# A change to a kernel

A Trainium2 kernel in raw Bass. Each change is traced through the code before it is run; then its result is given, and at the end why.

## The inputs

From the reference program:

~~~python
kernel_name = 'mk_gps_d1_gnn_r8_0aa927'
~~~

The reference program's inputs, by name, type and shape:

~~~text
x: float32 [6250, 256]
src: int32 [200000]
dst: int32 [200000]
L0_gnn_W: float32 [256, 256]
L0_gnn_attn_fc: float32 [4, 128]
L0_gnn_ln_gamma: float32 [256]
L0_gnn_ln_beta: float32 [256]
L0_gnn_ffn_w: float32 [256, 256]
L0_gnn_ffn_b: float32 [256]
L0_mix_Wqkv: float32 [768, 256]
L0_mix_bqkv: float32 [768]
L0_mix_Wproj: float32 [256, 256]
L0_mix_bproj: float32 [256]
L0_mix_temperature: float32 [1, 8, 1, 1]
L0_ffn_gamma: float32 [256]
L0_ffn_beta: float32 [256]
L0_ffn_Wr: float32 [256, 8]
L0_ffn_br: float32 [8]
L0_ffn_W1: float32 [8, 256, 512]
L0_ffn_b1: float32 [8, 512]
L0_ffn_W2: float32 [8, 512, 256]
L0_ffn_b2: float32 [8, 256]
~~~

## The kernel

This version passes the check below. Parts that the changes do not touch are left out, as marked.

~~~python
import math
from contextlib import ExitStack
import numpy as np
import concourse.bass as bass
from concourse import mybir
F32 = mybir.dt.float32
I32 = mybir.dt.int32
BF16 = mybir.dt.bfloat16
ALU = mybir.AluOpType
ACT = mybir.ActivationFunctionType
AX = mybir.AxisListType
P = 128
N = 6250
C = 256
E = 200000
NT = -(-N // P)
NP = NT * P
LAST = N - (NT - 1) * P
GH, GD = 4, 64
TW = C + GH
MH, MD = 8, 32
V1 = MD + 1
XD = MD + MD // 2
PAIRS = MH // 2
KVW = 2 * XD + 2 * V1
MAIN = MD // 2 * MD
TAIL = MD // 2 + MD + 1
FCH = MAIN // P
HEAD2 = 64
XE, HID = 8, 512
GT = 7
NG = NT // GT
TOK = GT * P
SEQ = 11
KEYS = 1 << SEQ
LEVELS = SEQ + 7
ROWBITS = 13
KEYTOP = 0x08000000
PADKEY = KEYTOP | ((1 << ROWBITS) - 1) << ROWBITS
EP = 125
EF = E // EP
U = 4
GE = U * P
NGR = -(-E // GE)
STEPS = -(-(NGR + NT - 1) // 4) * 4
LAPS = STEPS // 4
AGT = STEPS - NGR + 1
PLAN = 512
BIG = float(2.0 ** 100)
ROOM = 30800
SWAP1, SWAP2 = 32, 38
LATE = 5
LN_EPS = 1e-5
SCALE = float(MD) ** 0.25
# ... lines 55 to 57 left out
class At:
    def __init__(self, lap, slot, per):
        self.lap, self.slot, self.per = lap, slot, per
    @property
    def n(self):
        return self.lap * self.per + self.slot
    def __add__(self, d):
        s = self.slot + d
        return At(self.lap + s // self.per, s % self.per, self.per)
    def fixed(self):
        return isinstance(self.lap, int)
    def inside(self, end):
        return not self.fixed() or self.n < end
    def after(self, n):
        return not self.fixed() or self.n >= n
class Order:
    def __init__(self, engine, sem, idle=None):
        self.engine, self.sem, self.idle, self.count = engine, sem, idle, 0
    def mark(self, instruction):
        instruction.then_inc(self.sem, 1)
        self.count = self.count + 1
    def settle(self, alone=True):
        self.engine.wait_ge(self.sem, self.count)
        if self.idle is not None and alone:
            self.engine.sem_inc(self.idle, 1)
    def then(self, instruction, alone=True):
        self.mark(instruction)
        self.settle(alone)
    def laps(self, lap, base, per):
        self.count = base + lap * per
def build(nc, t):
    ctx = ExitStack()
    with ctx:
        _build(nc, t, ctx)
def _build(nc, t, ctx):
    def sb(name, shape, dt=F32):
        return ctx.enter_context(nc.sbuf_tensor(name, shape, dt))
    def sem(name):
        return ctx.enter_context(nc.semaphore(name))
    def over(ap, pattern, offset=0):
        return bass.AP(ap.tensor, ap.offset + offset, [list(ap.ap[0])] + [list(x) for x in pattern])
    table = nc.dram_tensor("table", [NP, TW], F32).ap()
    q_dram = nc.dram_tensor("q_dram", [NP, MH * XD], F32).ap()
    kv_dram = nc.dram_tensor("kv_dram", [NP, PAIRS, KVW], F32).ap()
    mix_dram = nc.dram_tensor("mix_dram", [NP, C], F32).ap()
    sorted_dram = nc.dram_tensor("sorted_dram", [P * KEYS // GE, GE], I32).ap()
    ident = sb("ident", [P, P])
    agg = sb("agg", [P, AGT, TW])
    sd_tab = sb("sd_tab", [P, NT, 2 * GH])
    row_tab = sb("row_tab", [P, NT, 2 * GH])
# ... lines 108 to 111 left out
    OHT = sb("OHT", [P, 4, U, P], BF16)
# ... lines 113 to 128 left out
    def carve(*shape, at=None):
# ... lines 130 to 139 left out
        elif len(shape) == 4:
            v = v.rearrange("p (a b c d) -> p a b c d", a=shape[0], b=shape[1], c=shape[2])
        return v
    key = [carve(KEYS), carve(KEYS)]
    flip = carve(8)
# ... lines 145 to 159 left out
    kvs = carve(2, PAIRS, KVW)
    whs = carve(2, TW)
    small = carve(2, 48)
    half = carve(2 * MH)
# ... lines 164 to 171 left out
    G = carve(4, U, TW)
    Gw = carve(2, U, TW)
    OH = carve(4, U, P)
    eb = carve(2, 3, U * GH)
    feat = carve(2, 2, MAIN)
    feat_tail = carve(2, 2, HEAD2)
# ... lines 178 to 220 left out
    pbank = [ctx.enter_context(nc.psum_tensor(f"bank{i}", [P, 512], F32)) for i in range(8)]
# ... lines 222 to 259 left out
    oht_copied = sem("oht_copied")
    s_made = sem("s_made")
    z_done = sem("z_done")
    w_done = sem("w_done")
    gw_done = sem("gw_done")
    agg_made = sem("agg_made")
    agg_added = sem("agg_added")
    unit_loaded = [sem(f"unit_loaded{i}") for i in range(4)]
    feat_done = sem("feat_done")
# ... lines 269 to 287 left out
    s_w4 = sem("s_w4")
    s_wb = sem("s_wb")
    s_w4e = sem("s_w4e")
    g_loaded = sem("g_loaded")
    x4_loaded = sem("x4_loaded")
    var_ready = sem("var_ready")
    rstd_ready = sem("rstd_ready")
    tr_ready = sem("tr_ready")
    tr_made = sem("tr_made")
    tr_copied = sem("tr_copied")
    ff_made = sem("ff_made")
    ff_copied = sem("ff_copied")
    logt_made = sem("logt_made")
    log_copied = sem("log_copied")
    log_made = sem("log_made")
    rexp_ask = sem("rexp_ask")
    rexp_done = sem("rexp_done")
    eps_ask = sem("eps_ask")
    eps_done = sem("eps_done")
    h_made = sem("h_made")
    h_copied = sem("h_copied")
    ye_made = sem("ye_made")
    ye_done = sem("ye_done")
    out_ready = sem("out_ready")
    out_stored = sem("out_stored")
    out_last = sem("out_last")
    x4_ask = sem("x4_ask")
    kv_parts = sem("kv_parts")
    wfull_ready = sem("wfull_ready")
    wt_made = sem("wt_made")
    wt_copied = sem("wt_copied")
    b2_made = sem("b2_made")
    b2_done = sem("b2_done")
    KL = -(-NT // 4)
    LAPS_K = PAIRS * KL
    assert NT % 4 == 1 and LAPS_K + NT < LAPS - 1
    def alone(engine, s, value):
        engine.wait_ge(s, value)
        engine.sem_inc(idle, 1)
    block = ctx.enter_context(nc.Block())
    @block.sync
    def _(sp):
        sp.wait_ge(s_vconst, 1)
        sp.dma_start(key[0][0:EP, 0:EF].bitcast(I32), t["src"].rearrange("(p f) -> p f", p=EP)).then_inc(s_edges_in, 16)
        sp.dma_start(key[1][0:EP, 0:EF].bitcast(I32), t["dst"].rearrange("(p f) -> p f", p=EP)).then_inc(s_edges_in, 16)
        def store_tile(a):
            rows = bass.ds(a.n * P, P)
            sp.wait_ge(proj_copied, a.n + 1)
            sp.dma_start(table[rows, :], whs[:, a.slot, :]).then_inc(st_out[a.slot], 16)
            sp.wait_ge(qkn_done, a.n + 1)
            sp.dma_start(q_dram[rows, :], qs[:, a.slot, :]).then_inc(st_out[a.slot], 16)
            sp.dma_start(kv_dram[rows, :, :], kvs[:, a.slot, :, :]).then_inc(st_out[a.slot], 16)
        def stores(first, end):
            with sp.Fori(first // 2, end // 2) as i:
                store_tile(At(i, 0, 2))
                store_tile(At(i, 1, 2))
        swaps = [0]
        def swap(bit):
            swaps[0] += 1
            sp.wait_ge(s_swap_ask, swaps[0])
            w = 32 << (bit - 5)
            for p0 in range(0, P, 2 * w):
                sp.dma_start(key[1][p0:p0 + w, :], key[0][p0 + w:p0 + 2 * w, :]).then_inc(s_swap, 16)
                sp.dma_start(key[1][p0 + w:p0 + 2 * w, :], key[0][p0:p0 + w, :]).then_inc(s_swap, 16)
        store_tile(At(0, 0, 2))
        store_tile(At(0, 1, 2))
        stores(2, SWAP1)
        swap(5)
        stores(SWAP1, SWAP2)
        swap(6)
        swap(5)
        stores(SWAP2, NT - 1)
        store_tile(At(NT // 2, 0, 2))
        sp.wait_ge(s_sorted, 1)
        sp.dma_start(sorted_dram.rearrange("(p g) e -> p (g e)", p=P), key[0][:, :].bitcast(I32)).then_inc(s_sorted_out, 16)
        sp.wait_ge(s_sorted_out, 16)
        sp.dma_start(firsts[0:1, :].bitcast(I32), sorted_dram[0:NGR, 0:1].rearrange("g e -> e g"), allow_slow_non_contiguous=True).then_inc(s_firsts, 16)
        for i in range(2):
            sp.wait_ge(st_out[i], 48 * ((NT + 1 - i) // 2))
        sp.wait_ge(s_plan, 1)
        sp.dma_start(w_proj[:, :, :], t["WprojT"].rearrange("(c p) n -> p c n", p=P)).then_inc(s_w3, 16)
        def load_k(pair, j, s):
            if isinstance(j, int) and j == 0:
                if pair:
                    sp.wait_ge(kv_parts, NT * pair)
            else:
                sp.wait_ge(kv_parts, NT * pair + 4 * j + s - 3)
            sp.dma_start(unit_in[:, s, :], kv_dram[bass.ds((4 * j + s) * P, P), pair, :]).then_inc(unit_loaded[s], 16)
        def load_q(q, s):
            if isinstance(q, int) and q == 0:
                sp.wait_ge(kv_parts, NT * PAIRS)
            else:
                sp.wait_ge(feat_done, 3 * (NT * PAIRS + 4 * q + s - 3))
            sp.dma_start(unit_in[:, s, 0:2 * XD], q_dram[bass.ds(q * P, P), s * 2 * XD:(s + 1) * 2 * XD]).then_inc(unit_loaded[s], 16)
        def store_mix(q):
            sp.wait_ge(mix_copied, q + 1)
            sp.dma_start(mix_dram[bass.ds(q * P, P), :], mixo[:, :]).then_inc(mix_stored, 16)
# ... lines 385 to 413 left out
        def loads(a):
            g = a.n
            rows = bass.ds(g * TOK, TOK)
            if a.after(1):
                sp.wait_ge(b2_done, GT * g)
            sp.dma_start(gb[:, :, :], table[rows, 0:C].rearrange("(a p) n -> p a n", p=P)).then_inc(g_loaded, 16)
# ... lines 420 to 433 left out
        def store_out(a):
            sp.wait_ge(out_ready, a.n + 1)
            sp.dma_start(t["out"][bass.ds(a.n * TOK, TOK), :].rearrange("(a p) n -> p a n", p=P), ga[a.slot][:, :, :]).then_inc(out_stored, 16)
# ... lines 437 to 447 left out
    def _(pool):
# ... lines 449 to 490 left out
        for h in range(GH):
            for part, col in ((1, h), (0, GH + h)):
                pool.dma_start(a_blk[GD * (h % 2):GD * (h % 2) + GD, h // 2, col:col + 1],
                               t["attn_fc"][h, part * GD:(part + 1) * GD].rearrange("(n a) -> n a", a=1), allow_slow_non_contiguous=True).then_inc(s_w, 16)
                n += 1
        pool.wait_ge(s_w, 16 * n)
        o.then(pool.tensor_scalar(fac[:, 0:MH], fac[:, 0:MH], SCALE * SCALE, None, ALU.mult))
        o.then(pool.memset(fac[:, MH:2 * MH], SCALE))
        def normalise_x(a):
            s = a.slot
            v = small[:, s, :]
            alone(pool, stats_done, a.n + 1)
            o.then(pool.tensor_scalar(v[:, 2:3], v[:, 1:2], 1.0 / C, LN_EPS, ALU.mult, ALU.add), alone=False)
            o.then(pool.tensor_tensor(v[:, 3:4], v[:, 2:3], half[:, 0:1], ALU.pow))
            if a.after(2):
                alone(pool, xt_made, a.n - 1)
            pool.tensor_scalar(xn[:, s, :], xb[:, s, :], v[:, 0:1], v[:, 3:4], ALU.add, ALU.mult).then_inc(xn_done, 1)
        def normalise_qk(a):
            s = a.slot
# ... lines 510 to 513 left out
            while w > 1:
                o.then(pool.tensor_tensor(q3[:, :, 0:w], q3[:, :, 0:w], q3[:, :, w:2 * w], ALU.add), alone=False)
                w //= 2
            r = v[:, 16:32]
            o.then(pool.tensor_tensor(r, q3[:, :, 0], q3[:, :, 1], ALU.add))
            o.mark(pool.tensor_scalar(r[:, 0:MH], r[:, 0:MH], SCALE * SCALE, 1e-24, ALU.mult, ALU.max))
            o.mark(pool.tensor_scalar(r[:, MH:2 * MH], r[:, MH:2 * MH], 1e-24, None, ALU.max))
            o.settle()
            o.then(pool.tensor_tensor(v[:, 32:48], r, half[:, :], ALU.pow), alone=False)
            o.then(pool.tensor_tensor(r, v[:, 32:48], fac[:, :], ALU.mult), alone=False)
            if a.after(2):
                pool.wait_ge(st_out[s], 48 * (a.lap))
            rb = r.unsqueeze(2).to_broadcast([P, 2 * MH, MD])
            q2 = qs[:, s, :].rearrange("p (h d) -> p h d", d=XD)
            k2 = over(kvs[:, s, 0, :], [[KVW, PAIRS], [XD, 2], [1, MD]])
# ... lines 529 to 539 left out
        def tile1(a):
            if a.inside(NT - 2):
                normalise_x(a + 2)
            normalise_qk(a)
        PER = 15
# ... lines 545 to 566 left out
        def take_index(k):
            if k.after(4):
                alone(pool, gathered[k.slot], 16 * U * k.lap)
            pool.tensor_copy(ixbuf[:, k.slot, :].bitcast(I32), col_step[:, bass.ds(k.n, 1), :].rearrange("p a u -> p (a u)")).then_inc(idx_ready, 1)
        def gather(k):
            if (k + 1).inside(STEPS):
                take_index(k + 1)
            if k.after(4):
                pool.wait_ge(gw_done, k.n - 3)
            alone(pool, idx_ready, k.n + 1)
            for u in range(U):
                pool.indirect_dma_start(G[:, k.slot, u, :], None, table,
                                        bass.IndirectOffsetOnAxis(ap=ixbuf[:, k.slot, u:u + 1].bitcast(I32), axis=0)
                                        ).then_inc(gathered[k.slot], 16)
# ... lines 581 to 596 left out
    def _(act):
# ... lines 598 to 600 left out
        def load_x(a):
            if a.after(2):
                act.wait_ge(xn_done, a.n - 1)
            if a.fixed() and a.n == NT - 1:
                act.dma_start(xb[0:LAST, a.slot, :], t["x"][(NT - 1) * P:N, :]).then_inc(x_loaded[a.slot], 16)
            else:
                act.dma_start(xb[:, a.slot, :], t["x"][bass.ds(a.n * P, P), :]).then_inc(x_loaded[a.slot], 16)
        def stats(a):
            s = a.slot
            act.wait_ge(x_loaded[s], 16 * (a.lap + 1))
            if a.after(2):
                act.wait_ge(xn_done, a.n - 1)
            o.then(act.activation(junk[:, 0, :], xb[:, s, :], ACT.Copy, scale=-1.0 / C, accum_out=small[:, s, 0:1]))
            act.activation(junk[:, 1, :], xb[:, s, :], ACT.Square, bias=small[:, s, 0:1],
                           accum_out=small[:, s, 1:2]).then_inc(stats_done, 1)
            act.wait_ge(stats_done, a.n + 1)
        def copy_xt(a):
            s = a.slot
            act.wait_ge(xt_made, a.n + 1)
            if a.after(2):
                act.wait_ge(proj_made, a.n - 1)
            act.activation(xnT[:, s, :, :].rearrange("p c n -> p (c n)"), pbank[0 + s][:, 0:2 * P], ACT.Copy).then_inc(xt_copied, 1)
        def copy_proj(a):
            s = a.slot
            act.wait_ge(proj_made, a.n + 1)
            if a.after(2):
                act.wait_ge(qkn_done, a.n - 1)
                act.wait_ge(st_out[s], 48 * a.lap)
            o.mark(act.activation(qk[:, s, :], pbank[2 + s][:, :], ACT.Copy))
            o.mark(act.activation(sq[:, s, :], pbank[2 + s][:, :], ACT.Square))
            o.mark(act.activation(kvs[:, s, :, 2 * XD:KVW], pbank[4 + s][:, 0:MH * V1].rearrange("p (a e) -> p a e", a=PAIRS), ACT.Copy))
            o.mark(act.activation(whs[:, s, :], pbank[6 + s][:, 0:TW], ACT.Copy))
            o.mark(act.activation(sd_tab[:, bass.ds(a.n, 1), :].rearrange("p a n -> p (a n)"), pbank[6 + s][:, C:WIDTH1], ACT.Copy))
            o.settle()
            act.sem_inc(proj_copied, 1)
        def tile1(a):
            if a.inside(NT - 3):
                load_x(a + 3)
            if a.inside(NT - 2):
                stats(a + 2)
            if a.inside(NT - 1):
                copy_xt(a + 1)
            copy_proj(a)
        PER = 6
        act.wait_ge(s_const, 2)
        load_x(At(0, 0, 2))
        load_x(At(0, 1, 2))
        stats(At(0, 0, 2))
        stats(At(0, 1, 2))
        load_x(At(1, 0, 2))
        copy_xt(At(0, 0, 2))
        tile1(At(0, 0, 2))
        tile1(At(0, 1, 2))
        base = o.count
        with act.Fori(1, NT // 2 - 2) as i:
            o.laps(i - 1, base, 2 * PER)
            tile1(At(i, 0, 2))
            tile1(At(i, 1, 2))
        o.count = base + 2 * PER * (NT // 2 - 3)
        for n in range(NT - 5, NT):
            tile1(At(n // 2, n % 2, 2))
        act.wait_ge(s_plan, 1)
        act.wait_ge(s_rowtab, 1)
        def copy_oht(k):
            s = k.slot
            if k.after(4):
                act.wait_ge(s_made, k.n - 3)
            i = act.value_load(istep[0:1, bass.ds(k.n, 1)], min_val=0, max_val=AGT - 1)
            o.mark(act.activation(rowt[:, s, :], row_pl[:, bass.ds(i, 1), :, :].rearrange("p a b n -> p (a b n)"), ACT.Copy))
            act.wait_ge(oht_made, k.n + 1)
            o.mark(act.activation(OHT[:, s, :, :].rearrange("p u n -> p (u n)"), pbank[0][:, :], ACT.Copy))
            o.settle()
            act.sem_inc(oht_copied, 1)
        def exps(k):
            act.wait_ge(z_done, k.n + 1)
            if k.after(2):
                act.wait_ge(agg_made, k.n - 1)
            act.activation(Gw[:, k.slot % 2, :, C:TW], eb[:, k.slot % 2, 2, :].rearrange("p (u h) -> p u h", u=U), ACT.Exp).then_inc(w_done, 1)
        def lap(i, mode="", q=None):
            for s in range(4):
                k = At(i, s, 4)
                if (k + 2).inside(STEPS):
                    copy_oht(k + 2)
                if mode == "q" and s == 0 and not (isinstance(q, int) and q == 0):
                    copy_yst(q - 1)
                if (k + 1).inside(STEPS):
                    exps(k + 1)
                if mode == "q":
                    q_part(q, s)
        def copy_yt():
            act.activation(yT[:, :, :].rearrange("p c n -> p (c n)"), pbank[6][:, 0:2 * P], ACT.Copy).then_inc(yt_copied, 1)
        def copy_yst(q):
            act.wait_ge(y_made, 4 * q + 4)
            for p0 in (0, 64):
                o.mark(act.activation(ysT[p0:p0 + V1, :], pbank[7][p0:p0 + V1, :], ACT.Copy))
            o.settle()
            act.sem_inc(yst_copied, 1)
        def copy_mix(q):
            act.wait_ge(mix_made, q + 1)
            if not isinstance(q, int) or q > 0:
                act.wait_ge(mix_stored, 16 * q)
            act.activation(mixo[:, :], pbank[6][:, 0:C], ACT.Copy).then_inc(mix_copied, 1)
        def q_part(q, s):
            first = isinstance(q, int) and q == 0
            for j in range(3):
                n = 12 * q + 3 * s + j
                act.wait_ge(ft_made, n + 1)
                if j == 0 and (not first or s >= 2):
                    act.wait_ge(y_made, 4 * q + s - 1)
                lo, w = 4 * j, min(4, 2 * FCH + 1 - 4 * j)
                act.activation(featT[:, s % 2, lo:lo + w, :].rearrange("p c n -> p (c n)"),
                               pbank[3 + j][:, 0:w * P], ACT.Copy).then_inc(ft_copied, 1)
            if not first and s == 2:
                act.wait_ge(yt_made, q)
                copy_yt()
            if not first and s == 3:
                copy_mix(q - 1)
        copy_oht(At(0, 0, 4))
        copy_oht(At(0, 1, 4))
        exps(At(0, 0, 4))
        PER = 8
        for pair in range(PAIRS):
            l0 = pair * KL
            lap(l0)
            base = o.count
            with act.Fori(l0 + 1, l0 + KL - 1) as i:
                o.laps(i - (l0 + 1), base, PER)
                lap(i)
            o.count = base + PER * (KL - 2)
            lap(l0 + KL - 1)
            act.wait_ge(kv_parts, NT * (pair + 1))
            if pair:
                act.wait_ge(kvc_made, 2 * pair)
            o.mark(act.activation(kvT[:, 0:512], pbank[5][:, :], ACT.Copy))
            for p0 in (MAIN, MAIN + HEAD2):
                o.mark(act.activation(kvT[:, p0:p0 + HEAD2], pbank[6][:, 0:HEAD2], ACT.Copy))
            o.settle()
            act.sem_inc(kvt_copied, 1)
        lap(LAPS_K, "q", 0)
        base = o.count
        with act.Fori(LAPS_K + 1, LAPS_K + NT) as i:
            o.laps(i - (LAPS_K + 1), base, PER + 2)
            lap(i, "q", i - LAPS_K)
        o.count = base + (PER + 2) * (NT - 1)
        copy_yst(NT - 1)
        act.wait_ge(yt_made, NT)
        copy_yt()
        copy_mix(NT - 1)
        base = o.count
        with act.Fori(LAPS_K + NT, LAPS - 1) as i:
            o.laps(i - (LAPS_K + NT), base, PER)
            lap(i)
        o.count = base + PER * (LAPS - 1 - LAPS_K - NT)
        lap(LAPS - 1)
        act.wait_ge(w_done, STEPS)
        act.sem_inc(s_act3_end, 1)
        act.wait_ge(s_w4, 16 * S4_LOADS)
        def copy_transposed(a, ph):
            for j in range(4):
                act.wait_ge(tr_made, (2 * a.n + ph) * 4 + j + 1)
                for c in range(2):
                    w = min(2, GT - 2 * j)
                    o.mark(act.activation(xT[a.slot][:, c, 2 * j * P:(2 * j + w) * P], pbank[j % 2][:, c * 2 * P:(c * 2 + w) * P], ACT.Copy))
                o.settle()
                act.sem_inc(tr_copied, 1)
        def prepare(a, part):
            if part == 0:
                act.wait_ge(eps_ask, a.n + 1)
                act.activation(den[:, :, :], den[:, :, :], ACT.Exp).then_inc(eps_done, 1)
            if part == 2:
                copy_transposed(a, 0)
            if part == 5:
                copy_transposed(a, 1)
        def copy_logits(a):
            act.wait_ge(logt_made, a.n + 1)
            flat = wT[0:XE, :, :].rearrange("p a n -> p (a n)")
            for hf in range(2):
                o.mark(act.activation(flat[:, hf * (TOK // 2):(hf + 1) * (TOK // 2)], pbank[hf][0:XE, 0:TOK // 2], ACT.Identity, bias=br[0:XE, 0:1]))
            o.settle()
            act.sem_inc(log_copied, 1)
        def exp_router(a):
            act.wait_ge(rexp_ask, a.n + 1)
            act.activation(rt[:, 7, :, 0], rt[:, 7, :, 0], ACT.Exp).then_inc(rexp_done, 1)
        def experts(a, ahead=True):
            for e in range(XE):
                if ahead:
                    prepare(a + 1, e)
                for c in range(4):
                    for hf in range(2):
                        n = (a.n * XE + e) * 8 + 2 * c + hf
                        act.wait_ge(h_made, n + 1)
                        if c == 0 and hf == 0 and (e or a.after(1)):
                            act.wait_ge(ye_made, (a.n * XE + e) * GT)
                        act.activation(hT[:, c, hf * (TOK // 2):(hf + 1) * (TOK // 2)], pbank[4 + (2 * c + hf) % 2][:, 0:TOK // 2],
# ... lines 795 to 813 left out
    def _(dve):
# ... lines 815 to 822 left out
        for j in range(7):
            o.then(dve.tensor_scalar(flipi[:, 0:1], flip[:, 0:1].bitcast(I32), j, 1, ALU.logical_shift_right, ALU.bitwise_and))
            o.then(dve.tensor_copy(pc[:, 10:11], flipi[:, 0:1]))
            o.then(dve.tensor_scalar(pc[:, 1 + j:2 + j], pc[:, 10:11], -2.0, 1.0, ALU.mult, ALU.add))
        o.mark(dve.memset(pc[:, 8:9], 1.0))
        o.settle()
# ... lines 829 to 852 left out
        def swap32():
            nonlocal cur
            o.then(dve.transpose(key[1 - cur][:, :], key[cur][:, :]))
            cur = 1 - cur
# ... lines 857 to 894 left out
        o.then(dve.tensor_copy(firsts[0:1, :], junk2[0:1, :].bitcast(I32)))
        o.then(dve.tensor_tensor(firsts[0:1, :], firsts[0:1, :], start_b[0:1, :], ALU.add))
        o.then(dve.memset(firsts[0:1, 0:1], 0.0))
        dve.sem_inc(s_firsts_b, 1)
        dve.wait_ge(s_firsts_b, 2)
        o.then(dve.tensor_copy(start_b[:, :], pbank[0][:, 0:NGR]))
        for b in range(4):
            o.then(dve.tensor_scalar(junk2[:, :], start_b[:, :], dsp[:, b:b + 1], None, ALU.is_le, ALU.add, accum_out=pc[:, b:b + 1]))
        o.then(dve.tensor_scalar(pc[:, 0:4], pc[:, 0:4], -1.0, None, ALU.add))
        o.mark(dve.tensor_copy(pidx[:, :], pc[:, 0:4]))
        o.then(dve.tensor_tensor(pc[:, 4:8], dsp[:, 0:4], pc[:, 0:4], ALU.subtract))
# ... lines 906 to 937 left out
        o.mark(dve.tensor_copy(row_tab[:, :, 0:GH], sd_tab[:, :, GH:2 * GH]))
        o.then(dve.tensor_tensor(sh, sd_tab[:, :, GH:2 * GH], dmax[:].unsqueeze(1).to_broadcast([P, NT, GH]), ALU.add))
        o.then(dve.scalar_tensor_tensor(sh, sh, 0.2, sh, ALU.mult, ALU.max))
        o.then(dve.memset(row_pl[:, :, :, :], 0.0))
# ... lines 942 to 952 left out
        o.mark(dve.memset(zero_b[:], 0.0))
        neg3 = neg_big[:, :].rearrange("p (u n) -> p u n", u=U)
        o.mark(dve.memset(neg3[:, :, 0:GH], -BIG))
        o.mark(dve.memset(neg3[:, :, GH:2 * GH], 0.0))
        dve.wait_ge(qkn_done, NT)
        for i in range(2):
            dve.wait_ge(st_out[i], 48 * ((NT + 1 - i) // 2))
        o.then(dve.memset(coef[:, 0:1], 1.0 / N))
        o.mark(dve.memset(coef[0:MD, 0:1], 0.5 / N))
        h = MD // 2
        for p0 in (0, HEAD2):
            o.mark(dve.memset(coef[p0 + MD:p0 + HEAD2, 1:2], SCALE ** 4 / N))
            o.mark(dve.memset(coef[p0:p0 + MD, 1:2], SCALE ** 2 / N))
            o.settle()
            o.mark(dve.memset(coef[p0 + MD:p0 + MD + h, 1:2], SCALE ** 2 / N))
            o.mark(dve.memset(coef[p0:p0 + h, 1:2], 1.0 / N))
        o.then(dve.memset(feat_tail[:, :, :, :], 0.0))
        o.mark(dve.memset(feat_tail[:, :, :, TAIL - 1:TAIL], 1.0))
        o.mark(dve.memset(kv_tail[:, :, :], 0.0))
        o.mark(dve.memset(ysT[:, :], 0.0))
        o.mark(dve.memset(zmax[:], -3e38))
        o.mark(dve.memset(agg[:], 0.0))
        o.settle()
        dve.sem_inc(s_plan, 1)
        dve.sem_inc(s_rowtab, 1)
        def one_hot(k):
            s = k.slot
            if k.after(4):
                dve.wait_ge(agg_made, k.n - 3)
            dve.tensor_tensor(OH[:, s, :, :], iota_f[:].unsqueeze(1).to_broadcast([P, U, P]),
                              row_step[:, bass.ds(k.n, 1), :].rearrange("p a u -> p (a u)").unsqueeze(2).to_broadcast([P, U, P]),
                              ALU.is_equal).then_inc(oh_done, 1)
        def scores(k):
            s, h = k.slot, k.slot % 2
            ps = pbank[1 + h][:, 512 - 8 * U:512].rearrange("p (u n) -> p u n", u=U)
            z, lk, e = (eb[:, h, j, :].rearrange("p (u n) -> p u n", u=U) for j in range(3))
            dve.wait_ge(s_made, k.n + 1)
            dve.wait_ge(gathered[s], 16 * U * (k.lap + 1))
            if k.after(2):
                dve.wait_ge(w_done, k.n - 1)
            o.then(dve.tensor_tensor(z, ps[:, :, 0:GH], G[:, s, :, C:TW], ALU.add))
            o.then(dve.scalar_tensor_tensor(lk, z, 0.2, z, ALU.mult, ALU.max))
            o.mark(dve.tensor_tensor(zmax[:], zmax[:], lk, ALU.max))
            dve.tensor_tensor(e, lk, ps[:, :, GH:2 * GH], ALU.subtract).then_inc(z_done, 1)
        def weigh(k):
            s, h = k.slot, k.slot % 2
            dve.wait_ge(w_done, k.n + 1)
            over_h = Gw[:, h, :, C:TW].unsqueeze(3).to_broadcast([P, U, GH, GD])
            dve.tensor_tensor(Gw[:, h, :, 0:C].rearrange("p u (h d) -> p u h d", h=GH),
                              G[:, s, :, 0:C].rearrange("p u (h d) -> p u h d", h=GH), over_h, ALU.mult).then_inc(gw_done, 1)
        def row_tile(k):
            return dve.value_load(istep[0:1, bass.ds(k.n, 1)], min_val=0, max_val=AGT - 1)
        def add(k, i):
            dve.wait_ge(agg_made, k.n + 1)
            if k.after(1):
                alone(dve, agg_added, k.n)
            row = agg[:, bass.ds(i, 1), :].rearrange("p a n -> p (a n)")
            dve.tensor_tensor(row, row, pbank[1 + k.slot % 2][:, 0:TW], ALU.add).then_inc(agg_added, 1)
        def features(unit, s, loads, used):
            dve.wait_ge(unit_loaded[s], 16 * loads)
            used()
            f, ft = feat[:, s % 2, :, :], feat_tail[:, s % 2, :, :]
            x = unit_in[:, s, :]
            h = MD // 2
            dve.tensor_tensor(f.rearrange("p h (d i) -> p h d i", i=MD), over(x, [[XD, 2], [0, h], [1, MD]]),
                              over(x, [[XD, 2], [1, h], [1, MD]]), ALU.mult).then_inc(feat_done, 1)
            dve.tensor_tensor(ft[:, :, 0:h], over(x, [[XD, 2], [1, h]]), over(x, [[XD, 2], [1, h]], h), ALU.mult).then_inc(feat_done, 1)
            dve.tensor_copy(ft[:, :, h:h + MD], over(x, [[XD, 2], [1, MD]])).then_inc(feat_done, 1)
        def k_features(pair, j, s):
            def used():
                if isinstance(j, int) and j == 0 and s < 2:
                    if pair:
                        dve.wait_ge(kv_parts, NT * pair)
                else:
                    dve.wait_ge(kv_parts, NT * pair + 4 * j + s - 1)
            per_pair = KL if s == 0 else KL - 1
            features(NT * pair + 4 * j + s, s, per_pair * pair + j + 1, used)
        def q_features(q, s):
            def used():
                if isinstance(q, int) and q == 0 and s < 2:
                    dve.wait_ge(kv_parts, NT * PAIRS)
                else:
                    dve.wait_ge(ft_made, 3 * (4 * q + s - 1))
            per_pair = KL if s == 0 else KL - 1
            features(NT * PAIRS + 4 * q + s, s, per_pair * PAIRS + q + 1, used)
        def normalise_y(q):
            dve.wait_ge(untr_made, q + 1)
            y3 = over(pbank[6][:, :], [[64, MH], [1, V1]])
            o.then(dve.reciprocal(yrec[:, :], y3[:, :, 0]))
            if not isinstance(q, int) or q > 0:
                dve.wait_ge(yt_made, q)
            o.then(dve.tensor_tensor(ysb[:, :].rearrange("p (h d) -> p h d", h=MH), y3[:, :, 1:V1],
                                     yrec[:, :].unsqueeze(2).to_broadcast([P, MH, MD]), ALU.mult))
            dve.sem_inc(y_done, 1)
        def lap(i, extra=None):
            for s in range(4):
                k = At(i, s, 4)
                weigh(k)
                if k.after(1):
                    tile = row_tile(k + -1)
                if extra is not None:
                    extra(s)
                if (k + 1).inside(STEPS):
                    scores(k + 1)
                if k.after(1):
                    add(k + -1, tile)
                if (k + 3).inside(STEPS):
                    one_hot(k + 3)
        def q_extra(q):
            def extra(s):
                q_features(q, s)
                if s == 1 and not (isinstance(q, int) and q == 0):
                    normalise_y(q - 1)
            return extra
        one_hot(At(0, 0, 4))
        one_hot(At(0, 1, 4))
        one_hot(At(0, 2, 4))
        scores(At(0, 0, 4))
        STEP = 3
        for pair in range(PAIRS):
            l0 = pair * KL
            lap(l0, lambda s: k_features(pair, 0, s))
            base = o.count
            per = 4 * STEP
            with dve.Fori(1, KL - 1) as j:
                o.laps(j - 1, base, per)
                lap(j + l0, lambda s: k_features(pair, j, s))
            o.count = base + per * (KL - 2)
            lap(l0 + KL - 1, lambda s: k_features(pair, KL - 1, s) if s == 0 else None)
            for half_ in range(2):
                dve.wait_ge(kvc_made, 2 * pair + half_ + 1)
                if half_ == 0:
                    for c in range(FCH):
                        src = over(pbank[7][:, :], [[HEAD2, 2], [1, V1]], c * P)
                        o.mark(dve.tensor_scalar(kvm[:, 2 * pair:2 * pair + 2, c, :], src, coef[:, 0:1] if c == 0 else 1.0 / N, None, ALU.mult))
                else:
                    for p0 in (0, HEAD2):
                        o.mark(dve.tensor_scalar(kv_tail[p0:p0 + TAIL, pair, p0:p0 + V1], pbank[7][p0:p0 + TAIL, p0:p0 + V1], coef[p0:p0 + TAIL, 1:2], None, ALU.mult))
                o.settle()
                dve.sem_inc(kvc_copied, 1)
        lap(LAPS_K, q_extra(0))
        base = o.count
        per = 4 * STEP + 2
        with dve.Fori(1, NT) as q:
            o.laps(q - 1, base, per)
# ... lines 1098 to 1106 left out
        lap(LAPS - 1)
        add(At(LAPS - 1, 3, 4), row_tile(At(LAPS - 1, 3, 4)))
        dve.wait_ge(agg_added, STEPS)
        o.then(dve.tensor_reduce(dmax[:], zmax[:].rearrange("p u h -> p h u"), AX.X, ALU.max))
        dve.sem_inc(s_edges_end, 1)
        dve.wait_ge(s_w4, 16 * S4_LOADS)
        dve.wait_ge(s_mall, 2)
        def variance(src):
            for j in range(GT):
                o.mark(dve.bn_stats(st[:, j, :], src[:, j, :]))
            alone(dve, vord_s, o.count)
            for j in range(GT):
                o.mark(dve.bn_aggr(mv[:, j, :], st[:, j, :]))
            o.settle()
            o.then(dve.tensor_scalar(mv[:, :, 1], mv[:, :, 1], LN_EPS, None, ALU.add))
            dve.sem_inc(var_ready, 1)
        def norm(g, n, src, dst, gamma=None, beta=None):
            dve.wait_ge(rstd_ready, 3 * g + n + 1)
            for j in range(GT):
                o.mark(dve.tensor_scalar(dst[:, j, :], src[:, j, :], mv[:, j, 0:1], rs[:, j:j + 1], ALU.subtract, ALU.mult))
            o.settle()
            if gamma is not None:
                o.then(dve.tensor_tensor(dst, dst, gamma.unsqueeze(1).to_broadcast([P, GT, C]), ALU.mult))
                o.then(dve.tensor_tensor(dst, dst, beta.unsqueeze(1).to_broadcast([P, GT, C]), ALU.add))
        L, eq, r1, m1, r2, m2, tmp, w = (rt[:, j, :, :] for j in range(8))
        def top(values, mask, best):
            o.then(dve.tensor_reduce(best[:, :, 0], values, AX.X, ALU.max))
            o.then(dve.tensor_tensor(eq, values, best[:, :, 0:1].to_broadcast([P, GT, XE]), ALU.is_equal))
            o.then(dve.tensor_tensor(eq, eq, dsp[:, 32:40].unsqueeze(1).to_broadcast([P, GT, XE]), ALU.mult))
            o.then(dve.tensor_reduce(best[:, :, 1], eq, AX.X, ALU.max))
            o.then(dve.tensor_tensor(mask, eq, best[:, :, 1:2].to_broadcast([P, GT, XE]), ALU.is_equal))
        def prepare(a, part):
            g, x = a.n, ga[a.slot]
            tiles = bass.ds(g * GT, GT)
            if part == 0:
                o.then(dve.tensor_tensor(den[:, :, :], mxs[:].unsqueeze(1).to_broadcast([P, GT, GH]), row_tab[:, tiles, GH:2 * GH], ALU.subtract))
                dve.sem_inc(eps_ask, 1)
                dve.wait_ge(eps_done, g + 1)
                o.then(dve.tensor_scalar(den[:, :, :], den[:, :, :], 1e-15, None, ALU.mult))
                o.then(dve.tensor_tensor(den[:, :, :], den[:, :, :], agg[:, tiles, C:TW], ALU.add))
                o.then(dve.reciprocal(den[:, :, :], den[:, :, :]))
                if a.after(2):
                    dve.wait_ge(out_stored, 16 * (g - 1))
                for hh in range(GH):
                    o.mark(dve.tensor_tensor(x[:, :, hh * GD:(hh + 1) * GD], agg[:, tiles, hh * GD:(hh + 1) * GD],
                                             den[:, :, hh:hh + 1].to_broadcast([P, GT, GD]), ALU.mult))
                o.settle()
                dve.wait_ge(g_loaded, 32 * g + 16)
                o.then(dve.tensor_tensor(x, x, gb[:, :, :], ALU.add))
                dve.sem_inc(x4_ask, 1)
                variance(x)
# ... lines 1158 to 1160 left out
            if part == 3:
                for j in range(GT):
                    dve.wait_ge(ff_made, g * GT + j + 1)
                    if j == 0:
                        dve.sem_inc(x4_ask, 1)
                    dve.tensor_tensor(x[:, j, :], pbank[2 + j % 2][:, 0:C], ff_b[:, :], ALU.add).then_inc(ff_copied, 1)
                dve.wait_ge(ff_copied, (g + 1) * GT)
                dve.wait_ge(x4_loaded, 32 * (g + 1))
                o.then(dve.scalar_tensor_tensor(gb[:, :, :], x, 0.0, gb[:, :, :], ALU.max, ALU.add))
                if a.fixed() and g == 0:
                    dve.wait_ge(s_wb, 16)
                o.then(dve.tensor_tensor(gb[:, :, :], gb[:, :, :], b_proj.unsqueeze(1).to_broadcast([P, GT, C]), ALU.add))
                dve.wait_ge(g_loaded, 32 * g + 32)
                o.then(dve.tensor_tensor(gb[:, :, :], gb[:, :, :], gc[:, :, :], ALU.add))
                variance(gb)
            if part == 4:
# ... lines 1177 to 1180 left out
            if part == 6:
                dve.wait_ge(log_made, g + 1)
                o.then(dve.tensor_copy(L, pbank[2][:, 0:GT * XE].rearrange("p (a e) -> p a e", a=GT)))
                top(L, m1, r1)
                o.then(dve.scalar_tensor_tensor(tmp, m1, -3e38, L, ALU.mult, ALU.add))
                top(tmp, m2, r2)
                o.then(dve.tensor_tensor(w[:, :, 0], r2[:, :, 0], r1[:, :, 0], ALU.subtract))
                dve.sem_inc(rexp_ask, 1)
            if part == 7:
# ... lines 1190 to 1194 left out
                for j in range(GT):
                    dve.wait_ge(b2_made, g * GT + j + 1)
                    dve.tensor_tensor(x[:, j, :], gb[:, j, :], pbank[2 + j % 2][:, 0:C], ALU.add).then_inc(b2_done, 1)
        def router_weights(a):
            dve.wait_ge(rexp_done, a.n + 1)
            o.then(dve.tensor_scalar(r1[:, :, 2], w[:, :, 0], 1.0, None, ALU.add))
            o.then(dve.reciprocal(r1[:, :, 3], r1[:, :, 2]))
            o.then(dve.tensor_tensor(r1[:, :, 4], r1[:, :, 3], w[:, :, 0], ALU.mult))
            o.mark(dve.tensor_tensor(m1, m1, r1[:, :, 3:4].to_broadcast([P, GT, XE]), ALU.mult))
            o.mark(dve.tensor_tensor(m2, m2, r1[:, :, 4:5].to_broadcast([P, GT, XE]), ALU.mult))
            o.settle()
            o.then(dve.tensor_tensor(wfull[a.slot], m1, m2, ALU.add))
            dve.sem_inc(wfull_ready, 1)
        def experts(a, ahead=True):
            y = ga[a.slot]
            for e in range(XE):
                if ahead:
                    prepare(a + 1, e)
                for j in range(GT):
# ... lines 1214 to 1219 left out
                    dve.scalar_tensor_tensor(y[:, j, :], pbank[6 + (e * GT + j) % 2][:, 0:C], wfull[a.slot][:, j, e:e + 1], y[:, j, :],
                                             ALU.mult, ALU.add).then_inc(ye_done, 1)
                if ahead and e == 6:
                    router_weights(a + 1)
            dve.wait_ge(ye_done, (a.n + 1) * XE * GT)
            dve.sem_inc(out_ready, 1)
        o.then(dve.tensor_scalar(dsp[:, 32:40], dsp[:, 8:16], -1.0, float(XE), ALU.mult, ALU.add))
        base = o.count
        for part in range(XE):
# ... lines 1229 to 1241 left out
    def _(pe):
# ... lines 1243 to 1249 left out
        def transpose_x(a):
            s = a.slot
            pe.wait_ge(xn_done, a.n + 1)
            if a.after(2):
                pe.wait_ge(xt_copied, a.n - 1)
            for c in range(2):
                ins = pe.transpose(pbank[s][:, c * P:(c + 1) * P], xn[:, s, c * P:(c + 1) * P], ident[:])
            ins.then_inc(xt_made, 1)
        def project(a):
            s = a.slot
            pe.wait_ge(xt_copied, a.n + 1)
            if a.after(2):
                pe.wait_ge(proj_copied, a.n - 1)
            row = last_row if a.fixed() and a.n == NT - 1 else ones
# ... lines 1264 to 1270 left out
        def tile1(a):
            if a.inside(NT - 1):
                transpose_x(a + 1)
            project(a)
# ... lines 1275 to 1300 left out
        def open_kv():
            for bnk, w in ((5, MAIN), (6, HEAD2)):
                z = zero_b[:].unsqueeze(1).to_broadcast([P, 4, P]) if w == MAIN else zero_b[:, 0:w]
                pe.matmul(pbank[bnk][:, 0:w], zero_b[:], z, start=True, stop=False, skip_group_check=True)
        def transpose_oh(k):
            s = k.slot
            pe.wait_ge(oh_done, k.n + 1)
            if k.after(1):
                pe.wait_ge(oht_copied, k.n)
            for u in range(U):
                ins = pe.transpose(pbank[0][:, u * P:(u + 1) * P], OH[:, s, u, :], ident[:])
            ins.then_inc(oht_made, 1)
        def row_scores(k):
            s, h = k.slot, k.slot % 2
            pe.wait_ge(oht_copied, k.n + 1)
            if k.after(2):
                pe.wait_ge(z_done, k.n - 1)
            w = 2 * GH
            out = pbank[1 + h][:, 512 - U * w:512]
            pe.matmul(out, ones_b[:], neg_big[:], start=True, stop=False, skip_group_check=True)
            for u in range(U):
                for j in range(4):
                    ins = pe.matmul(out[:, u * w:(u + 1) * w], OHT[:, s, u, :], rowt[:, s, j * w:(j + 1) * w],
                                    start=False, stop=(j == 3), skip_group_check=True)
            ins.then_inc(s_made, 1)
        def sum_rows(k):
            s, h = k.slot, k.slot % 2
            pe.wait_ge(gw_done, k.n + 1)
            if k.after(2):
                pe.wait_ge(agg_added, k.n - 1)
            for u in range(U):
                ins = pe.matmul(pbank[1 + h][:, 0:TW], OH[:, s, u, :], Gw[:, h, u, :], start=(u == 0), stop=(u == U - 1))
            ins.then_inc(agg_made, 1)
        def kv_part(pair, j, s):
            pe.wait_ge(feat_done, 3 * (NT * pair + 4 * j + s + 1))
            for hh in range(2):
                v1 = unit_in[:, s, 2 * XD + hh * V1:2 * XD + (hh + 1) * V1]
                for bnk, f in ((5, feat[:, s % 2, hh, :]), (6, feat_tail[:, s % 2, hh, :])):
                    ins = pe.matmul(pbank[bnk][HEAD2 * hh:HEAD2 * hh + V1, 0:MAIN if bnk == 5 else HEAD2], v1, f,
                                    start=False, stop=False, skip_group_check=True)
            ins.then_inc(kv_parts, 1)
        def kv_turn(pair):
            pe.wait_ge(kvt_copied, pair + 1)
            if pair:
                pe.wait_ge(kvc_copied, 2 * pair)
            for c in range(4):
                ins = pe.transpose(pbank[7][:, c * P:(c + 1) * P], kvT[:, c * P:(c + 1) * P], ident[:])
            ins.then_inc(kvc_made, 1)
            pe.wait_ge(kvc_copied, 2 * pair + 1)
            pe.transpose(pbank[7][:, 0:P], kvT[:, MAIN:MAIN + 2 * HEAD2], ident[:]).then_inc(kvc_made, 1)
        def ft_part(q, s):
            first = isinstance(q, int) and q == 0
            pe.wait_ge(feat_done, 3 * (NT * PAIRS + 4 * q + s + 1))
            for j in range(3):
                n = 12 * q + 3 * s + j
                if not first or s > 0:
                    pe.wait_ge(ft_copied, n - 2)
                for x in range(4 if j < 2 else 1):
                    src = feat[:, s % 2, j, x * P:(x + 1) * P] if j < 2 else feat_tail[:, s % 2, :, :].rearrange("p h n -> p (h n)")
                    ins = pe.transpose(pbank[3 + j][:, x * P:(x + 1) * P], src, ident[:])
                ins.then_inc(ft_made, 1)
        def y_part(q, s):
            pe.wait_ge(ft_copied, 12 * q + 3 * s + 3)
            if s == 0 and not (isinstance(q, int) and q == 0):
                pe.wait_ge(yst_copied, q)
            out = pbank[7][:, s * P:(s + 1) * P]
            pe.matmul(out[0:HEAD2 + V1, :], kv_tail[:, s, :], featT[:, s % 2, 2 * FCH, :], start=True, stop=False, skip_group_check=True)
            for hh in range(2):
                for c in range(FCH):
                    ins = pe.matmul(out[HEAD2 * hh:HEAD2 * hh + V1, :], kvm[:, 2 * s + hh, c, :], featT[:, s % 2, hh * FCH + c, :],
                                    start=False, stop=(c == FCH - 1), skip_group_check=True)
            ins.then_inc(y_made, 1)
# ... lines 1373 to 1390 left out
        def lap(i, extra=None, middle=None):
            for s in range(4):
                k = At(i, s, 4)
                if (k + 2).inside(STEPS):
                    transpose_oh(k + 2)
                if middle is not None:
                    middle(s)
                sum_rows(k)
                if (k + 2).inside(STEPS):
                    row_scores(k + 2)
                if extra is not None:
                    extra(s)
        def q_extra(q):
            def extra(s):
                if s != 1 and not (isinstance(q, int) and q == 0):
                    tail_part(q - 1, max(s - 1, 0))
                y_part(q, s)
            return extra
        transpose_oh(At(0, 0, 4))
        transpose_oh(At(0, 1, 4))
# ... lines 1411 to 1430 left out
        lap(LAPS - 1)
        pe.wait_ge(agg_made, STEPS)
        pe.sem_inc(s_pe3_end, 1)
        pe.wait_ge(s_w4, 16 * S4_LOADS)
        pe.wait_ge(mix_copied, NT)
        pe.wait_ge(agg_added, STEPS)
        def transposes(a, ph):
            g = a.n
            pe.wait_ge(tr_ready, 2 * g + ph + 1)
            for j in range(4):
# ... lines 1441 to 1443 left out
                elif ph > 0:
                    pe.wait_ge(tr_copied, (2 * g + ph) * 4)
                elif a.after(1):
                    pe.wait_ge(wt_copied, g)
                for jj in range(min(2, GT - 2 * j)):
# ... lines 1449 to 1452 left out
        def prepare(a, part):
# ... lines 1454 to 1456 left out
            if part == 3:
                pe.wait_ge(tr_copied, (2 * g + 1) * 4)
                for j in range(GT):
                    if j >= 2:
                        pe.wait_ge(ff_copied, g * GT + j - 1)
                    elif a.after(1):
                        pe.wait_ge(b2_done, g * GT)
                    for c in range(2):
# ... lines 1465 to 1479 left out
        def router(a):
            pe.wait_ge(tr_copied, (2 * a.n + 2) * 4)
            for hf in range(2):
                for c in range(2):
                    ins = pe.matmul(pbank[hf][0:XE, 0:TOK // 2], wr[:, c, :], xT[a.slot][:, c, hf * (TOK // 2):(hf + 1) * (TOK // 2)],
                                    start=(c == 0), stop=(c == 1))
            ins.then_inc(logt_made, 1)
        def second_bias(a):
            pe.wait_ge(wt_copied, a.n + 1)
            pe.wait_ge(ff_copied, (a.n + 1) * GT)
            for j in range(GT):
                if j >= 2:
                    pe.wait_ge(b2_done, a.n * GT + j - 1)
                pe.matmul(pbank[2 + j % 2][:, 0:C], wT[0:XE, j, :], b2[0:XE, :], start=True, stop=True).then_inc(b2_made, 1)
        def experts(a, ahead=True):
            x = xT[a.slot]
            for e in range(XE):
                if ahead:
                    prepare(a + 1, e)
                for c in range(4):
                    for hf in range(2):
                        r = 2 * c + hf
                        n = (a.n * XE + e) * 8 + r
                        if a.after(1) or e or r >= 2:
                            pe.wait_ge(h_copied, n - 1)
                        for kc in range(2):
# ... lines 1506 to 1512 left out
                for j in range(GT):
                    n = (a.n * XE + e) * GT + j
                    pe.wait_ge(h_copied, (a.n * XE + e + 1) * 8 - (1 if (j + 1) * P <= TOK // 2 else 0))
                    if e or j >= 2 or a.after(1):
                        pe.wait_ge(ye_done, n - 1)
                    for c in range(4):
# ... lines 1519 to 1533 left out
INPUTS = ("x", "src", "dst", "W", "WT", "attn_fc", "ln_gamma", "ln_beta", "ffn_w", "ffn_b", "WqkvT", "bqkv",
          "WprojT", "bproj", "temp", "gamma", "beta", "Wr", "br", "W1", "b1p", "W2", "b2")
def kernel(**inputs):
# ... lines 1537 to 1548 left out
    for name in INPUTS:
        a = _np.ascontiguousarray(laid[name])
        arrays["in_" + name] = a
        t[name] = nc.dram_tensor("in_" + name, a.shape, mybir.dt.from_np(a.dtype), kind="ExternalInput").ap()
    t["out"] = nc.dram_tensor("out", (N, C), F32, kind="ExternalOutput").ap()
# ... lines 1554 to 1557 left out
~~~

## The check

Each version is built for the chip and then run in the instruction-level simulator with its race detector on. The run must end, and the outputs must be finite and agree with the reference within bounds. A version can fail by a data race, a semaphore race, a deadlock, NaN or inf, wrong values, a read of memory that it has not written, or a refusal by the build. The simulator fills memory that was never written with NaN and refuses most reads of bytes that still belong to an earlier tile. The race detector takes semaphore waits and drains, with what follows from them, as order. Queue order serves between TensorE's matmuls and transposes, except in the row-tile case below; on another engine it does not order a compute instruction's write after an earlier compute instruction's read, whatever the distance. It also counts as data races, when nothing orders them, two engines on one PSUM bank and 32-partition quadrant, reads included; two matmuls from different row tiles of one tiling mode into one bank and quadrant; and two Pool instructions in which different Q7 cores both read or both write the same 16 partitions, the cores being counted from each operand's start partition. A wait on an engine's compute instruction covers its earlier compute instructions. Most reads of SBUF or PSUM bytes last written under another tensor's name are refused, padding included.

## Change 1, to the kernel above

~~~diff
--- before.py
+++ after.py
@@ -324,6 +324,8 @@
     def alone(engine, s, value):
         engine.wait_ge(s, value)
         engine.sem_inc(idle, 1)
+    def w_bank(k):
+        return pbank[1 + k.slot % 2][:, 320:320 + U * GH].rearrange("p (u h) -> p u h", u=U)
     block = ctx.enter_context(nc.Block())
     @block.sync
     def _(sp):
@@ -674,8 +676,10 @@
         def exps(k):
             act.wait_ge(z_done, k.n + 1)
             if k.after(2):
-                act.wait_ge(agg_made, k.n - 1)
-            act.activation(Gw[:, k.slot % 2, :, C:TW], eb[:, k.slot % 2, 2, :].rearrange("p (u h) -> p u h", u=U), ACT.Exp).then_inc(w_done, 1)
+                act.wait_ge(agg_added, k.n - 1)
+            e = eb[:, k.slot % 2, 2, :].rearrange("p (u h) -> p u h", u=U)
+            act.activation(w_bank(k), e, ACT.Exp).then_inc(w_done, 1)
+            act.activation(Gw[:, k.slot % 2, :, C:TW], e, ACT.Exp).then_inc(w_done, 1)
         def lap(i, mode="", q=None):
             for s in range(4):
                 k = At(i, s, 4)
@@ -752,7 +756,7 @@
             lap(i)
         o.count = base + PER * (LAPS - 1 - LAPS_K - NT)
         lap(LAPS - 1)
-        act.wait_ge(w_done, STEPS)
+        act.wait_ge(w_done, 2 * STEPS)
         act.sem_inc(s_act3_end, 1)
         act.wait_ge(s_w4, 16 * S4_LOADS)
         def copy_transposed(a, ph):
@@ -989,21 +993,23 @@
             dve.wait_ge(s_made, k.n + 1)
             dve.wait_ge(gathered[s], 16 * U * (k.lap + 1))
             if k.after(2):
-                dve.wait_ge(w_done, k.n - 1)
+                dve.wait_ge(w_done, 2 * (k.n - 1))
             o.then(dve.tensor_tensor(z, ps[:, :, 0:GH], G[:, s, :, C:TW], ALU.add))
             o.then(dve.scalar_tensor_tensor(lk, z, 0.2, z, ALU.mult, ALU.max))
             o.mark(dve.tensor_tensor(zmax[:], zmax[:], lk, ALU.max))
             dve.tensor_tensor(e, lk, ps[:, :, GH:2 * GH], ALU.subtract).then_inc(z_done, 1)
         def weigh(k):
             s, h = k.slot, k.slot % 2
-            dve.wait_ge(w_done, k.n + 1)
-            over_h = Gw[:, h, :, C:TW].unsqueeze(3).to_broadcast([P, U, GH, GD])
+            dve.wait_ge(w_done, 2 * (k.n + 1))
+            over_h = w_bank(k).unsqueeze(3).to_broadcast([P, U, GH, GD])
             dve.tensor_tensor(Gw[:, h, :, 0:C].rearrange("p u (h d) -> p u h d", h=GH),
                               G[:, s, :, 0:C].rearrange("p u (h d) -> p u h d", h=GH), over_h, ALU.mult).then_inc(gw_done, 1)
         def row_tile(k):
             return dve.value_load(istep[0:1, bass.ds(k.n, 1)], min_val=0, max_val=AGT - 1)
         def add(k, i):
             dve.wait_ge(agg_made, k.n + 1)
+            if (k + 2).inside(STEPS):
+                dve.wait_ge(s_made, k.n + 3)
             if k.after(1):
                 alone(dve, agg_added, k.n)
             row = agg[:, bass.ds(i, 1), :].rearrange("p a n -> p (a n)")
@@ -1052,10 +1058,10 @@
                     tile = row_tile(k + -1)
                 if extra is not None:
                     extra(s)
+                if k.after(1):
+                    add(k + -1, tile)
                 if (k + 1).inside(STEPS):
                     scores(k + 1)
-                if k.after(1):
-                    add(k + -1, tile)
                 if (k + 3).inside(STEPS):
                     one_hot(k + 3)
         def q_extra(q):
~~~

### Trace

1. The hunks, in order.
- `w_bank(k)`: a [128, 4, 4] fp32 view of `pbank[1 + k.slot % 2]`, columns 320 to 335.
- `exps`: the wait becomes `agg_added >= k.n - 1`; two Exp activations, one into `w_bank(k)`, one into `Gw[..., C:TW]`, each adding 1 to `w_done`.
- ACT tail: `w_done >= 2 * STEPS`.
- `scores`: `w_done >= 2 * (k.n - 1)`. `weigh`: `w_done >= 2 * (k.n + 1)`, and it reads `w_bank(k)` instead of `Gw`.
- `add`: new wait `s_made >= k.n + 3` when step k+2 exists.
- DVE `lap`: `add(k - 1)` now stands before `scores(k + 1)`.

2. Constants and columns. NGR = ceil(200000/512) = 391, NT = 49, STEPS = ceil(439/4)·4 = 440, LAPS = 110. In banks 1 and 2, `sum_rows` writes columns 0 to 259, `row_scores` writes 480 to 511, `w_bank` takes 320 to 335. The columns are disjoint and inside 512. All accesses span 128 partitions. The Trainium skill, page "PSUM — Partial Sum Buffer", states that two engines on one bank and quadrant collide even at different columns, reads included. So every pair of engines on these banks needs an order.

3. Legality. ScalarE writes fp32 to PSUM, a 4-byte dtype. `weigh` has one PSUM input (`over_h`) and one SBUF input (`G`), within the limit of one PSUM tensor input. `exps(k)` writes `w_bank(k)` under the bank's own name before `weigh(k)` reads it, held by `w_done >= 2(k+1)`. The same page states that a `start=True` matmul clears bits, not data; and `sum_rows(k)` comes after `weigh(k)` through `gw_done >= k+1` in any case.

4. Counts on `w_done`. After `exps(k)` the value is 2(k+1): 2, 4, ..., 880. `weigh(0)` waits 2, `weigh(439)` waits 880, the tail waits 880. `scores(2)` waits 2, that is both reads of `eb` slot 0 by `exps(0)`. `scores(439)` waits 876, both of `exps(437)`. All increments come from ACT, so no wait can be met by different increments. The two activations read the same `e` and write different memories.

5. Does the reordering deadlock? DVE order per step k: weigh(k), add(k-1), scores(k+1), one_hot(k+3). PE per step k: transpose_oh(k+2), sum_rows(k), row_scores(k+2). ACT per step k: copy_oht(k+2), exps(k+1).
- `add(0)` at DVE step 1 waits `agg_made >= 1` and `s_made >= 3`, which is `row_scores(2)` at PE step 0. That waits `oht_copied >= 3` (ACT step 0, before `exps(1)`) and `z_done >= 1` (`scores(0)`, prologue). `sum_rows(0)` before it waits `weigh(0)`. All are earlier.
- `exps(2)` at ACT step 1 waits `z_done >= 3` and `agg_added >= 1`; DVE step 1 gives add(0), then scores(2). DVE step 1 begins with `weigh(1)`, needing `exps(1)` at ACT step 0. No cycle.
- Middle, k = 200: `add(199)` waits `s_made >= 202`, `row_scores(201)`, which `scores(201)` directly after waits for as well (`s_made >= k.n + 1` = 202). The new wait only comes one instruction earlier, so it adds no dependency beyond placing `add`'s `agg_made >= 200` ahead of `scores`; `sum_rows(199)` precedes `row_scores(201)` on PE, so that one was implied.
- End: `add(437)` waits `s_made >= 440`, the last value. `add(438)` and `add(439)` skip the wait if fixed. `lap(LAPS - 1)` is fixed; there `add(435)` gets `At(108, 3)`, fixed, wait 438. In a dynamic lap up to 108 the largest is `add(434)`, wait 437. All are reachable.

6. The chain on one bank, h = k % 2, as now written: row_scores(k) PE write, add(k-2) DVE read, scores(k) DVE read, exps(k) ACT write, weigh(k) DVE read, sum_rows(k) PE write, row_scores(k+2) PE write, add(k) DVE read. Each link:
- row_scores(k) to add(k-2): `s_made >= (k-2) + 3`.
- row_scores(k) to scores(k): `s_made >= k+1`.
- add(k-2) to exps(k): `agg_added >= k - 1`. scores(k) to exps(k): `z_done >= k+1`, raised by the last `ps` read and covering the earlier one.
- exps(k) to weigh(k): `w_done >= 2(k+1)`.
- weigh(k) to sum_rows(k): `gw_done >= k+1`; this also orders exps(k) before it. add(k-2) to sum_rows(k): `agg_added >= k - 1`.
- row_scores(k+2) against exps(k), weigh(k): its own waits are `oht_copied >= k+3` and `z_done >= k+1` only. It stands behind `sum_rows(k)` on PE, whose `pe.wait_ge(gw_done, k+1)` holds the queue, and TensorE queue order counts. So it starts after weigh(k), exps(k) and add(k-2).
- sum_rows(k) to add(k): `agg_made >= k+1`.
First trips: exps(0) follows scores(0), which follows row_scores(0). exps(1) on bank 2 follows scores(1). The PE prologue with `row_scores(0)` and `row_scores(1)` is left out. Last trips: sum_rows(438), add(438) on bank 1 with no row_scores(440); exps(439) on bank 2 waits `agg_added >= 438`, add(437). Every link has its wait.

7. Is exps(k+2)'s write to `w_bank` ordered after weigh(k)'s read of the same bytes? It waits `agg_added >= k+1`, add(k), a later DVE instruction than weigh(k); a wait on an engine's compute instruction covers its earlier compute instructions. For k = 0: `exps(2)` waits 1, add(0), issued after weigh(0). Ordered.

8. The dropped wait `agg_made >= k.n - 1` in `exps`. It kept the write to `Gw[:, h, :, C:TW]` behind `sum_rows(k-2)`'s read. Now `agg_added >= k - 1` is add(k-2), which waited `agg_made >= k - 1`. The order follows through. `sum_rows(k)` still reads `Gw[..., C:TW]`: `gw_done >= k+1` follows weigh(k), which waited for both activations, 2(k+1).

9. `weigh(k)` writes `Gw[:, h, :, 0:C]`, which `sum_rows(k-2)` read. DVE step k-1 ran add(k-2) after `agg_made >= k - 1`, and scores(k) after `s_made >= k+1`; both precede weigh(k) on the queue. The neighbours of the moved `add`: it touches `agg` and the bank, `scores` touches `eb`, `zmax`, `G` and reads the bank on the same engine. add after add keeps `alone(dve, agg_added, k.n)`. `add` makes no `o.mark`, so `STEP = 3` holds; `exps` makes none, so `PER = 8` holds.

10. Other users of banks 1 and 2. Phase one uses `pbank[0 + s]` and `pbank[2 + s]`; `exps(0)` comes after `row_scores(0)` and after ACT's own settled copies. After the loop, PE waits `agg_added >= STEPS`; add(439) is later on DVE than weigh(439), which followed exps(439). `tail_part` is left out; the printed lines of the q phase name banks 3 to 7 only. Values: the same Exp of the same `e` in fp32 reaches `weigh`.

11. Weighing. No deadlock, count mismatch or unordered pair was found. The riskiest new access is the ACT write into `w_bank(k)` against `row_scores(k+2)` and add(k-2) on the same bank; `pe.wait_ge(gw_done, k.n + 1)` in `sum_rows` and `act.wait_ge(agg_added, k.n - 1)` close it. The version is expected to pass.

Verdict before the run: it passes the check (chance of passing: 85 in 100).

### Result

The version passed the check. It also gave the right result on a Trainium2 chip.

## Why change 1 passed

A near version failed with a data race:

~~~text
PsumBankConflict: PSUM bank conflict (core 0): DVE READ(bank1) and the earlier PE WRITE(bank1) both use PSUM bank 1, partitions 0-31, and nothing orders them: the earlier instruction is PE instruction #600 and engine DVE is only synchronized with PE instructions through #583.
Prior Instruction I-11857 :  PE Matmult out=[dt.float32@bank1_set+504:[[512, 128], [1, 8]]] in=[dt.bfloat16@rowt_set+88:[[128, 128], [1, 8]], dt.bfloat16@OHT_set+1408:[[2048, 128], [1, 128]]] start_tensor_calc=False stop_tensor_calc=True tile_size=(128, 128) tile_position=(0, 0)  update:S[s_made]++1
[cut]
~~~

From that version to this one:

~~~diff
--- before.py
+++ after.py
@@ -1009,4 +1009,6 @@
         def add(k, i):
             dve.wait_ge(agg_made, k.n + 1)
+            if (k + 2).inside(STEPS):
+                dve.wait_ge(s_made, k.n + 3)
             if k.after(1):
                 alone(dve, agg_added, k.n)
~~~

The weakest place was the reordering in the DVE `lap`. In the passing kernel `add(k + -1, tile)` stood after `scores(k + 1)`, whose `dve.wait_ge(s_made, k.n + 1)` already held the queue until `row_scores(k + 1)` had finished writing the same bank. Moved ahead, `add(k)` keeps only `agg_made >= k.n + 1`, which covers PE through `sum_rows(k)`; `row_scores(k + 2)` comes next on PE into `pbank[1 + h]`. The line `dve.wait_ge(s_made, k.n + 3)` restores the order.

The near version lacks that line. Its message names the PE write: `bank1_set+504`, width 8, from `rowt` and `OHT`, updating `s_made`. That is the last matmul of `row_scores`: 512 − 32 + 3·8 = 504. The DVE read is not printed; it is likely `add` reading `[:, 0:TW]`. From #583 to #600 is 17, matching the 1 + 16 matmuls of `row_scores` after `sum_rows`.

Columns 0 to 259 and 480 to 511 are disjoint, yet they conflict. The rule comes from the Trainium skill, "PSUM — Partial Sum Buffer": two engines on one bank and quadrant collide whatever the columns, with an error and wrong reads. The message agrees. The near version on a chip: not run.

The trace in hindsight. The forecast was right. Step 6 decided it, with the link "row_scores(k) to add(k-2): `s_made >= (k-2) + 3`", the very line the near version lacks; step 2 gave the rule. Step 11 ranked the ACT write into `w_bank` as riskiest, while the near version failed at the moved `add`. Steps 6 and 10 rested on left-out lines: the PE prologue calls of `row_scores` and `tail_part`. Step 5 took the left-out DVE and PE laps to follow the printed pattern. The pass settles these for the check, and the chip run gave the right result.

To carry over. When a read of a PSUM bank is moved earlier on its engine's queue, list the waits of the instructions it jumps over, and check each TensorE write to that bank, disjoint columns included, for a wait that still orders it.
